# A change to a kernel

A Trainium2 kernel in raw Bass. Each change is traced through the code before it is run; then its result is given, and at the end why.

## The inputs

From the reference program:

~~~python
kernel_name = 'mk_gnn_resnorm_d2_gnn_r32_5ffcd7'
_drawn_inputs = setup_inputs
def setup_inputs(seed: int=0):
    np.random.seed(seed)
    _w = jnp.asarray
    def _rec_inputs():
        import jax
        import jax.numpy as jnp
        _gk = jax.random.key(seed)
        x = -0.000202 + 1 * jax.random.normal(jax.random.fold_in(_gk, 1), (3125, 128), jnp.float32)
        _s = jax.random.randint(jax.random.fold_in(_gk, 2), (50000,), 0, 3125, jnp.int32)
        _d = jax.random.randint(jax.random.fold_in(_gk, 3), (50000,), 0, 3125, jnp.int32)
        _loop = jnp.arange(3125, dtype=jnp.int32)
        src = jnp.concatenate([_s, _d, _loop])
        dst = jnp.concatenate([_d, _s, _loop])
        _o = jnp.argsort(dst, stable=True)
        src = src[_o]
        dst = dst[_o]
        return (x, src, dst)
    x, src, dst = _rec_inputs()
    def _L0_gnn_setup():
        import jax, jax.numpy as jnp
        import numpy as np
        K = 3
        ALPHA = 0.5
        key = jax.random.key(seed)
        k1, k2, k3, k4 = jax.random.split(key, 4)
        N, E, D_IN, D_OUT = (50000, 20000, 128, 128)
        h = jax.random.normal(k1, (N, D_IN), dtype=jnp.float32)
        W = jax.random.normal(k2, (D_OUT, D_IN), dtype=jnp.float32) * (1.0 / np.sqrt(D_IN))
        src = jax.random.randint(k3, (E,), 0, N, dtype=jnp.int64)
        dst = jax.random.randint(k4, (E,), 0, N, dtype=jnp.int64)
        return {'h': h, 'W': W, 'src': src, 'dst': dst}
    _L0_gnn_all = _L0_gnn_setup()
    _L0_gnn_in = {k: v for k, v in _L0_gnn_all.items() if k in ('W',)}
    del _L0_gnn_all
    def _L1_gnn_setup():
        import jax, jax.numpy as jnp
        import numpy as np
        N_NODES = 50000
        N_EDGES = 25000
        H = 128
        LN_EPS = 1e-05
        key = jax.random.key(seed)
        ks = jax.random.split(key, 8)
        x = jax.random.normal(ks[0], (N_NODES, H), dtype=jnp.float32)
        edge_index = jax.random.randint(ks[1], (2, N_EDGES), 0, N_NODES, dtype=jnp.int64)
        W1 = jax.random.normal(ks[2], (2 * H, H), dtype=jnp.float32) * 0.02
        b1 = jnp.zeros((H,), dtype=jnp.float32)
        W2 = jax.random.normal(ks[3], (H, 1), dtype=jnp.float32) * 0.02
        b2 = jnp.zeros((1,), dtype=jnp.float32)
        gamma = jnp.ones((H,), dtype=jnp.float32)
        beta = jnp.zeros((H,), dtype=jnp.float32)
        return {'x': x, 'edge_index': edge_index, 'W1': W1, 'b1': b1, 'W2': W2, 'b2': b2, 'gamma': gamma, 'beta': beta}
    _L1_gnn_all = _L1_gnn_setup()
    _L1_gnn_in = {k: v for k, v in _L1_gnn_all.items() if k in ('W1', 'b1', 'W2', 'b2', 'gamma', 'beta')}
    del _L1_gnn_all
    return {'x': x, 'src': src, 'dst': dst, 'L0_gnn_W': _L0_gnn_in['W'], 'L1_gnn_W1': _L1_gnn_in['W1'], 'L1_gnn_b1': _L1_gnn_in['b1'], 'L1_gnn_W2': _L1_gnn_in['W2'], 'L1_gnn_b2': _L1_gnn_in['b2'], 'L1_gnn_gamma': _L1_gnn_in['gamma'], 'L1_gnn_beta': _L1_gnn_in['beta']}
def setup_inputs(seed=0):
    import zlib
    import numpy as np
    out = dict(_drawn_inputs(seed))
    spreads = {'L1_gnn_b1': (0.0, 0.8), 'L1_gnn_gamma': (1.0, 0.2), 'L1_gnn_beta': (0.0, 0.1)}
    factors = {'L1_gnn_W1': 5.882, 'L1_gnn_W2': 5.657}
    for name, (base, spread) in spreads.items():
        noise = np.random.default_rng([zlib.crc32(name.encode()), seed]).standard_normal(out[name].shape)
        drawn = base * np.exp(spread * noise) if base else spread * noise
        out[name] = jnp.asarray(drawn.astype(out[name].dtype))
    for name, factor in factors.items():
        out[name] = (out[name] * factor).astype(out[name].dtype)
    return out
~~~

## The kernel

This version passes the check below. Parts that the changes do not touch are left out, as marked.

~~~python
import concourse.bass as bass
from concourse import mybir
from contextlib import ExitStack
def gnn_kernel(nc, x, src, dst, w0, w1, b1, w2, b2, gamma, beta, out):
    f32, i32 = mybir.dt.float32, mybir.dt.int32
    f16, f8 = mybir.dt.float16, mybir.dt.float8e4
    ALU, ACT = mybir.AluOpType, mybir.ActivationFunctionType
    ET = mybir.EngineType
    P = 128
    N, D = x.shape
    E = src.shape[0]
    NB = -(-N // P)
    NPAD = NB * P
    JW = 20
    CODES = NB * JW
    TPB = 4
    BPS = 4
    TPS = TPB * BPS
    BE = TPB * P
    SB = -(-E // (TPS * P))
    T = SB * TPS
    NBAT = SB * BPS
    TILES = -(-E // P)
    BATCHES = -(-TILES // TPB)
    TB = -(-T // P)
    QR = P // BPS
    LN_EPS = 1e-5
    USCALE = 32.0
    NM = 8
    ROUND_UP = 1.0308
    DEGREE_LIMIT = 63.0
    X_MAX, X_MIN = 16.0, 1.0 / 16
    GROUP = 5
    assert D == P and CODES <= 512 and NB % 2 == 1 and SB % 2 == 1 and N + QR <= NPAD and SB >= 5
    MAKER = "GGAGGGAGDGAGDGAG"
    PAIRS = ((2, 6), (10, 14))
    assert len(MAKER) == TPS and all(MAKER[i] == "A" for pair in PAIRS for i in pair)
    def tiles_in(n):
        return min(TPS, TILES - n * TPS) if isinstance(n, int) else TPS
    def tiles_of(b):
        return min(TPB, TILES - b * TPB) if isinstance(b, int) else TPB
    def batches_in(n):
        return min(BPS, BATCHES - n * BPS) if isinstance(n, int) else BPS
    def made(n, i):
        if MAKER[i] == "A":
            return n * len(PAIRS) + [i in pair for pair in PAIRS].index(True) + 1
        return n * MAKER.count(MAKER[i]) + MAKER[:i + 1].count(MAKER[i])
    ctx = ExitStack()
    with ctx:
        def sb(name, shape, dt):
            return ctx.enter_context(nc.sbuf_tensor(name, shape, dt))
        def sem(name):
            return ctx.enter_context(nc.semaphore(name))
        bank = [ctx.enter_context(nc.psum_tensor(f"bank{i}", [P, 512], f32)) for i in range(8)]
        src_table = nc.dram_tensor("src_table", (NPAD, 2 * D), f32, kind="Internal").ap()
        tgt_table = nc.dram_tensor("tgt_table", (NPAD, D), f32, kind="Internal").ap()
        xs = sb("xs", [P, NB, D], f32)
        hx_words = sb("hx", [P, max(NB * D, 3 * TB * P)], f32)
        hx = hx_words[:, 0:NB * D].rearrange("p (b k) -> p b k", k=D)
        ys_words = sb("ys", [P, max(NB * D, 2 * TB * P)], f32)
        ys = ys_words[:, 0:NB * D].rearrange("p (b k) -> p b k", k=D)
        UW = 2 * D + 2
        u0_words, u1_words = (sb(f"U{k}", [P, max(NB * UW // 2, 2 * TB * P + T)], f32) for k in range(2))
        U = [u[:, 0:NB * UW // 2].bitcast(f16).rearrange("p (b k) -> p b k", k=UW)
# ... lines 65 to 69 left out
        def carve(block, taken, sizes, dt=f32):
            words = 1
            for n in sizes:
                words *= n
            view = block[:, taken[0]:taken[0] + words]
            taken[0] += words
            view = view.bitcast(dt) if dt != f32 else view
            if len(sizes) == 1:
                return view
            if len(sizes) == 2:
                return view.rearrange("p (a b) -> p a b", b=sizes[1])
            return view.rearrange("p (a b c) -> p a b c", b=sizes[1], c=sizes[2])
        aggT = sb("aggT", [P, max(NPAD, 3 * TB * P)], f32)
        taken = [0]
        G = carve(region, taken, [2 * TPS, 2 * D])
# ... lines 85 to 88 left out
        S = [carve(region, taken, [TPB, D]) for _ in range(2)]
# ... lines 90 to 108 left out
        CODE, LOW, HIGH = range(3)
# ... lines 110 to 134 left out
        M = [sb(f"M{i}", [P, CODES], f16) for i in range(NM)]
        L = sb("L", [P, TPS, P], f16)
        H = [sb(f"H{i}", [P, NM, NB], f16) for i in range(TPS // NM)]
# ... lines 138 to 140 left out
        nout = sb("nout", [P, NB], f32)
        su = sb("su", [P, NB], f32)
        sh = sb("sh", [P, NB], f32)
        indeg = sb("indeg", [P, NB], f32)
        irt = sb("irt", [P, NB], f32)
        nin = sb("nin", [P, NB], f32)
        c1 = sb("c1", [P, NB], f32)
        c3 = sb("c3", [P, NB], f32)
        t1 = [sb(f"t1{i}", [P, D], f32) for i in range(2)]
        t2 = [sb(f"t2{i}", [P, D], f32) for i in range(2)]
# ... lines 151 to 176 left out
        x_loaded = sem("x_loaded")
# ... lines 178 to 187 left out
        base_ready = sem("base_ready")
        now_ready = sem("now_ready")
        code_ready = sem("code_ready")
        low_ready = {maker: sem(f"low_ready_{maker}") for maker in "DGA"}
        now_g_ready = sem("now_g_ready")
        now_a_ready = sem("now_a_ready")
        away_ready = sem("away_ready")
        hi_ready = sem("hi_ready")
        tile_done = sem("tile_done")
        carried = sem("carried")
        column_read = sem("column_read")
        staged = sem("staged")
        count_copied = sem("count_copied")
        outdeg_ready = sem("outdeg_ready")
        outroot_ready = sem("outroot_ready")
        u_ready = sem("u_ready")
        hop_psum = sem("hop_psum")
        hop_drained = sem("hop_drained")
        indeg_ready = sem("indeg_ready")
        inroot_ready = sem("inroot_ready")
        x3T_psum = sem("x3T_psum")
        x3T_ready = sem("x3T_ready")
        v_psum = sem("v_psum")
        var_ready = sem("var_ready")
        dev_ready = sem("dev_ready")
        y_ready = sem("y_ready")
        yT_psum = sem("yT_psum")
        yT_ready = sem("yT_ready")
        pq_psum = sem("pq_psum")
        p_ready = sem("p_ready")
        q_ready = sem("q_ready")
        y_tabled = sem("y_tabled")
        p_tabled = [sem(f"p_tabled{i}") for i in range(2)]
        q_tabled = [sem(f"q_tabled{i}") for i in range(2)]
# ... lines 222 to 261 left out
        block = ctx.enter_context(nc.Block())
        def chained(eng, name, before, length):
            done = [0]
            def link(ins=None):
                if ins is None:
                    assert done[0] == length, (name, done[0])
                    return
                done[0] += 1
                ins.then_inc(chain[name], 1)
                eng.wait_ge(chain[name], before + done[0])
            return link
        def load_four(engine, table, n, most):
            _, vals = nc.values_load_multi_w_load_instructions(
                table[0:1, bass.ds(n * BPS, BPS)], engines=[engine], min_val=0, max_val=most,
                skip_runtime_bounds_check_because="targets lie in 0..N-1, padding is N, places are clamped")
            return vals
        def in_pairs(eng, body, first, end, peeled=1):
            for n in range(first, first + peeled):
                body(n, n % 2)
            if end - first > peeled:
                with eng.Fori(first + peeled, end - 1, 2) as i:
                    body(i, 1)
                    body(i + 1, 0)
        def hold(eng, n):
            if not is_static(n):
                eng.nop(nofuse=True)
        def blk(a, b):
            return a[:, bass.ds(b, 1), :].rearrange("p o k -> p (o k)")
        def is_static(n):
            return isinstance(n, int)
        PASSES = OUT_DEGREE, IN_DEGREE, HOP1, HOP2, HOP3, ATTENTION = range(6)
        s_bank = [bank[b // 4][:, (b % 4) * D:(b % 4 + 1) * D] for b in range(NB)]
        def over_tiles(eng, body):
            body(0)
            with eng.Fori(1, TILES - 1, 1) as t:
                body(t)
            body(TILES - 1)
        def over_blocks(eng, body):
            body(0)
            with eng.Fori(1, NB - 1, 1) as b:
                body(b)
            body(NB - 1)
        def where_needed(eng):
            eng.wait_ge(flag_ready, 1)
            return eng.If(eng.value_load(flag[0:1, 0:1], min_val=0, max_val=1) > 0)
        HALVES = [(0, min(4, TB))] + ([(4, TB)] if TB > 4 else [])
        GROUPS = [(g, min(g + GROUP, NB)) for g in range(0, NB, GROUP)]
        def stores(p, end):
            return 16 * sum((min(e, N // P) > a) + (min(e, N // P) < e)
                            for g, (a, e) in enumerate(GROUPS[:end]) if g % 2 == p)
        @block.sync
        def _(sp):
# ... lines 314 to 356 left out
            def window(n, p):
# ... lines 358 to 366 left out
                for q in range(batches_in(n)):
                    at = n * (BPS * BE) + q * BE
                    size = min(E - at, BE) if is_static(n) else BE
                    if size > 0:
                        sp.dma_start(dstb[p][q * QR:(q + 1) * QR, 0:size],
                                     dst[bass.ds(at, size)].rearrange("(o e) -> o e", o=1)
                                     .broadcast_to([QR, size])).then_inc(win_loaded[p], 16)
            in_pairs(sp, window, 0, SB - 2, 3)
            window(SB - 2, 1)
            window(SB - 1, 0)
            for g, (b0, b_end) in enumerate(GROUPS):
                sp.wait_ge(res_ready, g + 1)
                whole = min(b_end, N // P)
                if whole > b0:
                    sp.dma_start(out[b0 * P:whole * P, :].rearrange("(b p) k -> p b k", p=P),
                                 res[g % 2][:, 0:whole - b0, :]).then_inc(stored[g % 2], 16)
                if whole < b_end:
                    sp.dma_start(out[whole * P:N, :], res[g % 2][0:N - whole * P, whole - b0, :])\
                      .then_inc(stored[g % 2], 16)
            for p in range(min(2, len(GROUPS))):
                sp.wait_ge(stored[p], stores(p, len(GROUPS)))
            with where_needed(sp):
                for k in range(3):
                    sp.wait_ge(s_features_ready, k + 1)
                    sp.dma_start(tgt_table.rearrange("(b p) k -> p b k", p=P), hx[:, :, :]).then_inc(s_tabled, 16)
                def general_tables(b):
                    sp.wait_ge(s_rows_ready, b + 1)
                    hold(sp, b)
                    here = bass.ds(b * P, P)
                    sp.dma_start(src_table[here, 0:D], Ps[0][:, :]).then_inc(s_rows_tabled, 16)
                    sp.dma_start(src_table[here, D:2 * D], t1[0][:, :]).then_inc(s_rows_tabled, 16)
                    sp.dma_start(tgt_table[here, :], Qs[0][:, :]).then_inc(s_rows_tabled, 16)
                over_blocks(sp, general_tables)
                def general_store(b):
                    sp.wait_ge(s_res_ready, b + 1)
                    hold(sp, b)
                    size = min(P, N - b * P) if is_static(b) else P
                    sp.dma_start(out[bass.ds(b * P, size), :], res[0][0:size, 0, :]).then_inc(s_stored, 16)
                over_blocks(sp, general_store)
                sp.wait_ge(s_stored, 16 * NB)
        @block.gpsimd
        def _(g):
            nc.gpsimd.memset(rows[:, 0, E // (P * P):TB, :], NPAD).then_inc(pads_set, 1)
            nc.gpsimd.memset(rows[:, 1, E // (P * P):TB, :], N).then_inc(pads_set, 1)
            nc.gpsimd.memset(xs[:, NB - 1, :], 0.0).then_inc(pads_set, 1)
            nc.gpsimd.memset(ident[:, :], 0.0).then_inc(ident_zero, 1)
            nc.gpsimd.iota(iota[:, :], pattern=[[1, 512]], base=0, channel_multiplier=0,
                           allow_small_or_imprecise_dtypes=True)
# ... lines 415 to 421 left out
            nc.gpsimd.affine_select(out=ident[:, :], in_=ident[:, :], compare_op=ALU.not_equal, fill=1.0,
                                    base=0, pattern=[[-1, P]], channel_multiplier=1).then_inc(consts_set, 1)
            nc.gpsimd.memset(region[:, 0:NB * NPAD // 4], 0.0).then_inc(count_zeroed, 1)
            g.wait_ge(base_ready, 1)
            def take(n, p):
                nc.gpsimd.tensor_copy(now_g[p][:, :], meta[:, bass.ds(n, 1), LOW, :].rearrange(
                    "p o t -> p (o t)")).then_inc(now_g_ready, 1)
            take(0, 0)
            def lows(n, p):
                g.wait_ge(now_g_ready, n + 1)
                mine = [i for i in range(tiles_in(n)) if MAKER[i] == "G"]
                for i in mine:
                    if not (is_static(n) and n == 0):
                        g.wait_ge(tile_done, n * TPS + i - TPS + 1)
                        hold(g, n)
                    nc.gpsimd.tensor_scalar(L[:, i, :], iota[:, 0:P], now_g[p][:, i:i + 1], None,
                                            ALU.is_equal).then_inc(low_ready["G"], 1)
                    if i == mine[len(mine) // 2] and not (is_static(n) and n == SB - 1):
                        if not (is_static(n) and n == 0):
                            g.wait_ge(low_ready["G"], n * MAKER.count("G"))
                        take(n + 1, 1 - p)
            in_pairs(g, lows, 0, SB - 2)
            lows(SB - 2, 1)
            lows(SB - 1, 0)
            nc.gpsimd.memset(aggT[:, 0:NPAD], 0.0).then_inc(sums_zeroed, 1)
            for p in range(2):
                g.wait_ge(p_tabled[p], 16 * ((NB + 1 - p) // 2))
            g.wait_ge(y_tabled, 16 * NB)
            def gather(n, p):
                if not (is_static(n) and n < 2):
                    for q in range(BPS):
                        g.wait_ge(gathered[p * BPS + q], 32 * (n - p))
                nc.gpsimd.tensor_copy(inow[p][:, :], idx[:, bass.ds(n * TPS, TPS)]).then_inc(inow_ready, 1)
                g.wait_ge(inow_ready, n + 1)
                for i in range(tiles_in(n)):
                    q = i // TPB
                    if i % TPB == 0 and not (is_static(n) and n < 2):
                        g.wait_ge(agg_psum, (n - 2) * BPS + q + 1)
                        hold(g, n)
                    nc.gpsimd.indirect_dma_start(
# ... lines 462 to 469 left out
            with where_needed(g):
                g.wait_ge(res_ready, len(GROUPS))
                nc.gpsimd.iota(s_node[:, :], pattern=[[1, NPAD]], base=0, channel_multiplier=0,
                               allow_small_or_imprecise_dtypes=True).then_inc(chain["s_set"], 1)
# ... lines 474 to 497 left out
        def _(dve):
# ... lines 499 to 505 left out
            nc.vector.tensor_copy(rowf[:, 0:2, :], ints[:, :, :]).then_inc(rowf_ready, 1)
            dve.wait_ge(colf_ready, 3 * len(HALVES))
            for k in range(3):
                nc.vector.memset(base[k][0:1, 0:4], 0)
# ... lines 510 to 534 left out
            def read_shared(b, at, q):
                if not (is_static(b) and b == 1):
                    dve.wait_ge(carried, b - 1)
                before = bank[(q - 1) % BPS][:, 0:CODES].rearrange("p (h j) -> p h j", j=JW)
                nc.vector.tensor_scalar(column[:, :, :], before[:, :, bass.ds(at, 1)],
                                        shared_is[:, bass.ds(b, 1)], None, ALU.mult).then_inc(column_read, 1)
            def add_shared(b, q):
                dve.wait_ge(tile_done, min((b + 1) * TPB, TILES) if is_static(b) else (b + 1) * TPB)
                dve.wait_ge(column_read, b)
                own = bank[q][:, 0:CODES].rearrange("p (h j) -> p h j", j=JW)[:, :, 0:1]
                nc.vector.tensor_tensor(own, own, column[:, :, :], ALU.add).then_inc(carried, 1)
            def take(n, p):
                nc.vector.tensor_copy(now[p][:, :, :], meta[:, bass.ds(n, 1), :, :].rearrange(
                    "p o a t -> p (o a) t")).then_inc(now_ready, 1)
# ... lines 549 to 589 left out
            def general_vector(dve):
# ... lines 591 to 599 left out
                def times(factor):
                    return factor[:, :].unsqueeze(2).broadcast_to([P, NB, D])
                for k in PASSES:
# ... lines 603 to 646 left out
                    if k == HOP3:
                        def node(b):
                            link = chained(dve, "s_nodes", b * 5, 5)
                            if not (is_static(b) and b == 0):
                                dve.wait_ge(s_rows_tabled, 48 * b)
                            nc.vector.tensor_copy(t2[0][:, :], blk(hx, b)).then_inc(s_asked, 1)
                            dve.wait_ge(s_served, 4 * b + 1)
                            nc.vector.tensor_copy(x3T[:, :], bank[7][:, 0:P]).then_inc(s_asked, 1)
                            dve.wait_ge(s_served, 4 * b + 2)
                            link(nc.vector.tensor_tensor(v[:, :], bank[7][:, 0:D], blk(xs, b), ALU.add))
                            link(normalise(link, 2 + b, t1[0][:, :]))
                            nc.vector.tensor_copy(blk(ys, b), t1[0][:, :]).then_inc(s_asked, 1)
                            dve.wait_ge(s_served, 4 * b + 3)
                            nc.vector.tensor_copy(yT[:, :], bank[7][:, 0:P]).then_inc(s_asked, 1)
                            dve.wait_ge(s_served, 4 * b + 4)
                            nc.vector.tensor_copy(Ps[0][:, :], bank[7][:, 0:D])
                            nc.vector.tensor_tensor(Qs[0][:, :], bank[7][:, D:2 * D], vec[:, B1, :], ALU.add)\
                              .then_inc(s_rows_ready, 1)
                        over_blocks(dve, node)
                link()
                def block(b):
                    link = chained(dve, "s_last", b * 11, 11)
                    if not (is_static(b) and b == 0):
                        dve.wait_ge(s_stored, 16 * b)
                    link(nc.vector.tensor_tensor(v[:, :], blk(s_sums, b), blk(ys, b), ALU.add))
                    link(normalise(link, 2 + NB + 2 * b, v[:, :]))
                    link(nc.vector.tensor_tensor(v[:, :], v[:, :], vec[:, GAMMA, :], ALU.mult))
                    link(nc.vector.tensor_tensor(v[:, :], v[:, :], vec[:, BETA, :], ALU.add))
                    link(nc.vector.tensor_tensor(v[:, :], v[:, :], blk(ys, b), ALU.add))
                    normalise(link, 3 + NB + 2 * b, res[0][:, 0, :]).then_inc(s_res_ready, 1)
                over_blocks(dve, block)
            def normalise(link, roots, to):
                link(nc.vector.bn_stats(bns[:, :], v[:, :]))
                hold(dve, roots)
                link(nc.vector.bn_aggr(mv[:, 0:2], bns[:, :]))
                nc.vector.tensor_copy(mv[:, 2:3], mv[:, 1:2]).then_inc(s_root_asked, 1)
                dve.wait_ge(s_root_ready, roots + 1)
                link(nc.vector.reciprocal(mv[:, 3:4], mv[:, 2:3]))
                return nc.vector.tensor_scalar(to, v[:, :], mv[:, 0:1], mv[:, 3:4], ALU.subtract, ALU.mult)
            dve.wait_ge(tile_done, TILES)
            nc.vector.tensor_scalar_max(deg[:, :], bank[4][:, 0:NB], 1.0).then_inc(outdeg_ready, 1)
            dve.wait_ge(outroot_ready, 1)
            link(nc.vector.reciprocal(nout[:, :], rt[:, :]))
            nc.vector.tensor_scalar(su[:, :], nout[:, :], USCALE, None, ALU.mult)
            link(nc.vector.tensor_scalar(sh[:, :], nout[:, :], 0.5 * USCALE, None, ALU.mult))
            dve.wait_ge(x_loaded, 32)
            def start(b, p):
                link = chained(dve, "start", b * 1, 1)
                nc.vector.tensor_scalar(blk(hx, b), blk(xs, b), sh[:, bass.ds(b, 1)], None, ALU.mult)
                link(nc.vector.tensor_scalar(blk(U[0], b)[:, 0:D], blk(xs, b), su[:, bass.ds(b, 1)], None,
                                             ALU.mult))
                nc.vector.scalar_tensor_tensor(out=blk(U[0], b)[:, D:2 * D], in0=blk(xs, b),
                                               scalar=su[:, bass.ds(b, 1)], in1=blk(U[0], b)[:, 0:D],
                                               op0=ALU.mult, op1=ALU.subtract).then_inc(u_ready, 1)
            in_pairs(dve, start, 0, NB)
            def scaled_sums(k, b, p, factor, plus, link):
                ps = bank[2 * (k % 2) + p]
                link(nc.vector.scalar_tensor_tensor(
                    out=t1[p][:, :], in0=ps[:, D:2 * D], scalar=factor, in1=plus, op0=ALU.mult, op1=ALU.add))
                nc.vector.scalar_tensor_tensor(
                    out=t2[p][:, :], in0=ps[:, 0:D], scalar=factor, in1=t1[p][:, :], op0=ALU.mult,
                    op1=ALU.add).then_inc(hop_drained, 1)
                dve.wait_ge(hop_drained, k * NB + b + 1)
            def split(k, b, p, link):
                u = blk(U[(k + 1) % 2], b)
                link(nc.vector.tensor_copy(u[:, 0:D], t2[p][:, :]))
                nc.vector.tensor_tensor(u[:, D:2 * D], t2[p][:, :], u[:, 0:D], ALU.subtract)\
                  .then_inc(u_ready, 1)
            def hop0(b, p):
                link = chained(dve, "hop0", b * 5, 5)
                here = bass.ds(b, 1)
                dve.wait_ge(hop_psum, b + 1)
                nc.vector.tensor_copy(indeg[:, here], bank[p][:, 2 * D:2 * D + 1]).then_inc(indeg_ready, 1)
                dve.wait_ge(inroot_ready, b + 1)
                link(nc.vector.tensor_scalar_max(nin[:, here], irt[:, here], 1.0))
                hold(dve, b)
                link(nc.vector.reciprocal(nin[:, here], nin[:, here]))
                nc.vector.tensor_scalar(c3[:, here], nin[:, here], 1.0 / USCALE, None, ALU.mult)
                link(nc.vector.scalar_tensor_tensor(out=c1[:, here], in0=nin[:, here], scalar=0.5,
                                                    in1=nout[:, here], op0=ALU.mult, op1=ALU.mult))
                scaled_sums(0, b, p, c1[:, here], blk(hx, b), link)
                split(0, b, p, link)
                link()
            def hop1(b, p):
                link = chained(dve, "hop1", b * 2, 2)
                dve.wait_ge(hop_psum, NB + b + 1)
                scaled_sums(1, b, p, c1[:, bass.ds(b, 1)], blk(hx, b), link)
                split(1, b, p, link)
                link()
            def hop2(c, p):
                drain, norm, product = c, c - 1, c - 3
                if not (is_static(c) and c >= NB):
                    link = chained(dve, "hop2", drain, 1)
                    dve.wait_ge(hop_psum, 2 * NB + drain + 1)
                    if not (is_static(c) and c < 2):
                        dve.wait_ge(x3T_psum, drain - 1)
                    scaled_sums(2, drain, p, c3[:, bass.ds(drain, 1)], blk(xs, drain), link)
                normed = not (is_static(c) and (c < 1 or c > NB))
                if normed:
                    link = chained(dve, "norm", norm * 3, 3)
                    dve.wait_ge(v_psum, norm + 1)
                    link(nc.vector.tensor_tensor(v[:, :], bank[5][:, 0:D], blk(xs, norm), ALU.add))
                    link(nc.vector.bn_stats(bns[:, :], v[:, :]))
                    hold(dve, c)
                    nc.vector.bn_aggr(mv[:, 0:2], bns[:, :]).then_inc(var_ready, 1)
                if not (is_static(c) and c < 3):
                    dve.wait_ge(p_ready, product + 1)
                    if not (is_static(c) and c < 5):
                        dve.wait_ge(q_tabled[1 - p], 8 * (product - (1 - p)))
                    nc.vector.tensor_tensor(Qs[1 - p][:, :], bank[6][:, D:2 * D], vec[:, B1, :], ALU.add)\
                      .then_inc(q_ready, 1)
                if normed:
                    dve.wait_ge(dev_ready, norm + 1)
                    link(nc.vector.reciprocal(mv[:, 3:4], mv[:, 2:3]))
                    nc.vector.tensor_scalar(blk(ys, norm), v[:, :], mv[:, 0:1], mv[:, 3:4], ALU.subtract,
                                            ALU.mult).then_inc(y_ready, 1)
                    dve.wait_ge(y_ready, norm + 1)
            dve.wait_ge(w_loaded, 16 * 7)
            in_pairs(dve, hop0, 0, NB)
            in_pairs(dve, hop1, 0, NB)
            for q in range(BPS):
                nc.vector.tensor_scalar(rowid[q * QR:(q + 1) * QR, :], basebc[q * QR:(q + 1) * QR, q:NBAT:BPS],
                                        place[q * QR:(q + 1) * QR, 0:1], float(-q * QR), ALU.add, ALU.add)
            in_pairs(dve, hop2, 0, NB, 5)
            for c in range(NB, NB + 3):
                hop2(c, c % 2)
            link = chained(dve, "verdict", 0, 4)
            nc.vector.memset(widest[:, NBAT - 1:NBAT], float(JW - 1))
            link(nc.vector.tensor_scalar_min(widest[:, 0:NBAT - 1], step_f[:, 1:NBAT], float(JW - 1)))
            link(nc.vector.tensor_tensor(
                beyond[:, :].rearrange("p (b t) -> p b t", t=TPB), jT[:, :].rearrange("p (b t) -> p b t", t=TPB),
                widest[:, :].unsqueeze(2).broadcast_to([P, NBAT, TPB]), ALU.subtract))
            AX = mybir.AxisListType
            nc.vector.tensor_reduce(excess[:, 0:1], beyond[:, :], AX.X, ALU.max)
# ... lines 781 to 788 left out
            def judge(link):
                nc.vector.tensor_reduce(excess[:, 3:4], largest[:, :], AX.X, ALU.max)
                link(nc.vector.tensor_reduce(excess[:, 4:5], largest[:, :], AX.X, ALU.min, negate=True))
                nc.vector.tensor_scalar(excess[:, 2:3], excess[:, 2:3], DEGREE_LIMIT, None, ALU.subtract)
                nc.vector.tensor_scalar(excess[:, 3:4], excess[:, 3:4], X_MAX, None, ALU.subtract)
                link(nc.vector.tensor_scalar(excess[:, 4:5], excess[:, 4:5], X_MIN, None, ALU.add))
                link(nc.vector.tensor_reduce(verdict[:, 0:1], excess[:, :], AX.X, ALU.max))
                link(nc.vector.tensor_scalar(verdict[:, 0:1], verdict[:, 0:1], 0.0, None, ALU.is_gt))
            judge(chained(dve, "verdict", 4, 4))
            nc.vector.tensor_copy(verdict_sums[:, :], verdict[:, :]).then_inc(verdict_ready, 1)
            def scores(n, p, q):
# ... lines 800 to 803 left out
                nc.vector.tensor_tensor(
                    S[q % 2][:, 0:m, :], bank[q % 2][:, 0:m * P].rearrange("p (t k) -> p t k", t=m),
                    G[:, p * TPS + q * TPB:p * TPS + q * TPB + m, 0:D], ALU.add).then_inc(s_done, 1)
                dve.wait_ge(s_done, b + 1)
                for i in range(m):
# ... lines 809 to 813 left out
            def weigh(n, p, q):
                b = n * BPS + q
                m = tiles_of(b)
                dve.wait_ge(w_ready, b + 1)
                if not (is_static(b) and b < 2):
                    dve.wait_ge(agg_psum, b - 1)
                nc.vector.tensor_tensor(
                    ohW[q % 2][:, 0:m, :], ohJ[p][:, q * TPB:q * TPB + m, :],
                    ws[q % 2][:, 0:m].unsqueeze(2).broadcast_to([P, m, JW]), ALU.mult).then_inc(ohw_ready, 1)
            def add_sums(b, q, first_target):
                dve.wait_ge(agg_psum, b + 1)
                if is_static(b) and b == 0:
                    dve.wait_ge(sums_zeroed, 1)
                else:
                    dve.wait_ge(agg_added, b)
                at = aggT[:, bass.ds(first_target, JW)]
                nc.vector.tensor_tensor(at, bank[2 + q % 2][:, 0:JW], at, ALU.add).then_inc(agg_added, 1)
            def attend(n, p):
                begin = is_static(n) and n == 0
# ... lines 833 to 865 left out
            def last(ins):
                done[0] += 1
                ins.then_inc(chain["last"], 1)
                return done[0]
# ... lines 870 to 913 left out
        def _(pe):
# ... lines 915 to 945 left out
            SLOTS = ((NB // 12, 2, 3), (2 * NB // 5, 0, 1), (3 * NB // 5, 3, 3), (NB - 2, 1, 1))
# ... lines 947 to 996 left out
            def target_part(n, p, q):
                b = n * BPS + q
                if q == 0:
                    pe.wait_ge(ohT_ready, n + 1)
                if not (is_static(b) and b < 2):
                    pe.wait_ge(s_done, b - 1)
                for i in range(tiles_of(b)):
                    z = nc.tensor.matmul(bank[q % 2][:, i * P:(i + 1) * P],
                                         ohT[p][q * QR:(q + 1) * QR, i * P:(i + 1) * P],
                                         qwin[p][q * QR:(q + 1) * QR, :], start=True, stop=True)
                z.then_inc(s_psum, 1)
            def sums(n, p, q):
                b = n * BPS + q
                m = tiles_of(b)
                pe.wait_ge(ohw_ready, b + 1)
                if not (is_static(b) and b < 2):
                    pe.wait_ge(agg_added, b - 1)
                for i in range(m):
                    z = nc.tensor.matmul(bank[2 + q % 2][:, 0:JW], G[:, p * TPS + q * TPB + i, D:2 * D],
                                         ohW[q % 2][:, i, :], start=i == 0, stop=i == m - 1)
                z.then_inc(agg_psum, 1)
            def attend(n, p):
                for q in range(batches_in(n)):
                    target_part(n, p, q)
                    if not (is_static(n) and n == 0 and q < 2):
                        sums(*((n, p, q - 2) if q >= 2 else (n - 1, 1 - p, q + BPS - 2)))
# ... lines 1023 to 1043 left out
                    def general_sums(t):
                        pe.wait_ge(s_hot_ready, k * TILES + t + 1)
                        if k in (HOP1, HOP2, HOP3):
                            pe.wait_ge(s_gathered[k - HOP1], 16 * (t + 1))
                        rhs = {OUT_DEGREE: one, IN_DEGREE: one, ATTENTION: s_rows[:, D:2 * D]}\
                            .get(k, s_rows[:, 0:D])
                        for b in range(NB):
                            z = nc.tensor.matmul(s_bank[b][:, 0:rhs.shape[1]], s_onehot[:, b * P:(b + 1) * P],
                                                 rhs[:, :], start=is_static(t) and t == 0 and b % 4 == 0,
                                                 stop=is_static(t) and t == TILES - 1
                                                 and (b % 4 == 3 or b == NB - 1))
                        z.then_inc(s_tile_done, 1)
# ... lines 1056 to 1074 left out
        def _(act):
            for a in range(3):
                for h, (k0, k1) in enumerate(HALVES):
                    act.wait_ge(colf_psum, a * len(HALVES) + h + 1)
                    nc.scalar.copy(colf[:, a, k0 * P:k1 * P], bank[2 * a + h][:, 0:(k1 - k0) * P])\
                      .then_inc(colf_ready, 1)
            act.wait_ge(base_psum, 1)
            nc.scalar.copy(basebc[:, :], bank[6][:, 0:NBAT]).then_inc(base_copied, 1)
            act.wait_ge(w0T_psum, 1)
            nc.scalar.mul(w0T[:, :], bank[7][:, 0:D], 0.5)
            act.wait_ge(base_ready, 1)
            act.wait_ge(consts_set, 1)
            def to_stage(b, q):
                if is_static(b) and b == BATCHES - 1:
                    act.wait_ge(carried, b)
                else:
                    act.wait_ge(column_read, b + 1)
                if not (is_static(b) and b < 2):
                    act.wait_ge(count_copied, b - 1)
                    hold(act, b)
                nc.scalar.activation(stage[q % 2][:, :, :],
                                     bank[q][:, 0:CODES].rearrange("p (h j) -> p h j", j=JW),
                                     ACT.Copy, scale=ROUND_UP, saturate=True).then_inc(staged, 1)
            def to_window(b, q, to):
                act.wait_ge(staged, b + 1)
                if is_static(b) and b == 0:
                    act.wait_ge(count_zeroed, 1)
                else:
                    act.wait_ge(count_copied, b)
                nc.scalar.copy(count_bytes[:, :, bass.ds(to, JW)], stage[q % 2][:, :, :].bitcast(u8))\
                  .then_inc(count_copied, 1)
            def take(n, p):
                nc.scalar.copy(now_a[p][:, :], meta[:, bass.ds(n, 1), LOW, :].rearrange("p o t -> p (o t)"))\
                  .then_inc(now_a_ready, 1)
            take(0, 0)
            def lows(n, p, k):
                pair = [i for i in PAIRS[k] if i < tiles_in(n)]
                if not pair:
                    return
                before = n * len(PAIRS) + k
                if not (is_static(before) and before == 0):
                    act.wait_ge(low_ready["A"], before)
                for m, i in enumerate(pair):
                    nc.scalar.activation(away[:, m, :], iota[:, 0:P], ACT.Square, bias=now_a[p][:, i:i + 1],
                                         scale=-1.0).then_inc(away_ready, 1)
                act.wait_ge(away_ready, 2 * before + len(pair))
                if not (is_static(n) and n == 0):
                    act.wait_ge(tile_done, n * TPS + pair[-1] - TPS + 1)
                step = PAIRS[k][1] - PAIRS[k][0]
                nc.scalar.activation(L[:, pair[0]:pair[-1] + 1:step, :], away[:, 0:len(pair), :], ACT.Relu,
                                     bias=one[:, 0:1], scale=-1.0).then_inc(low_ready["A"], 1)
            def lows_and_counts(n, p):
                first = load_four(ET.Activation, base[2], n, N)
                act.wait_ge(now_a_ready, n + 1)
                lows(n, p, 0)
                for q in range(tiles_in(n) // TPB):
# ... lines 1131 to 1134 left out
                    if q == 0:
                        lows(n, p, 1)
                        if not (is_static(n) and n == SB - 1):
                            if not (is_static(n) and n == 0):
                                act.wait_ge(away_ready, n * 2 * len(PAIRS))
                            take(n + 1, 1 - p)
            in_pairs(act, lows_and_counts, 0, SB - 2)
            lows_and_counts(SB - 2, 1)
            lows_and_counts(SB - 1, 0)
            for b in range((TILES - TPB) // TPB - 1, BATCHES):
                if b + 1 < BATCHES:
                    to_stage(b + 1, (b + 1) % BPS)
                to_window(b, b % BPS, act.value_load(base[2][0:1, b + 2:b + 3], min_val=0, max_val=N))
            act.wait_ge(outdeg_ready, 1)
            nc.scalar.sqrt(rt[:, :], deg[:, :]).then_inc(outroot_ready, 1)
            def in_root(b, p):
                act.wait_ge(indeg_ready, b + 1)
                nc.scalar.sqrt(irt[:, bass.ds(b, 1)], indeg[:, bass.ds(b, 1)]).then_inc(inroot_ready, 1)
            in_pairs(act, in_root, 0, NB)
            def node(c, p):
                if not (is_static(c) and c < 2):
                    act.wait_ge(yT_psum, c - 1)
                    if not (is_static(c) and c == 2):
                        act.wait_ge(pq_psum, c - 2)
                    hold(act, c)
                    nc.scalar.copy(yT[:, :], bank[7][:, 0:P]).then_inc(yT_ready, 1)
                if not (is_static(c) and c >= NB):
                    act.wait_ge(x3T_psum, c + 1)
                    if not (is_static(c) and c == 0):
                        act.wait_ge(v_psum, c)
                    hold(act, c)
                    nc.scalar.copy(x3T[:, :], bank[4][:, 0:P]).then_inc(x3T_ready, 1)
                if not (is_static(c) and (c < 1 or c > NB)):
                    act.wait_ge(var_ready, c)
                    nc.scalar.activation(mv[:, 2:3], mv[:, 1:2], ACT.Sqrt, bias=eps[:, 0:1]).then_inc(dev_ready, 1)
                if not (is_static(c) and c < 2):
                    act.wait_ge(pq_psum, c - 1)
                    if not (is_static(c) and c < 4):
                        act.wait_ge(p_tabled[p], 8 * (c - 2 - p))
                    nc.scalar.copy(Ps[p][:, :], bank[6][:, 0:D]).then_inc(p_ready, 1)
            in_pairs(act, node, 0, NB, 5)
            for c in (NB, NB + 1):
                node(c, c % 2)
            def sigmoids(n, p):
                for q in range(batches_in(n)):
                    b = n * BPS + q
                    m = tiles_of(b)
                    act.wait_ge(z_ready, b + 1)
                    if not (is_static(b) and b < 2):
                        act.wait_ge(ohw_ready, b - 1)
                    nc.scalar.activation(ws[q % 2][:, 0:m], zs[q % 2][:, 0:m], ACT.Sigmoid, bias=b2s[:, 0:1])\
                      .then_inc(w_ready, 1)
# ... lines 1187 to 1194 left out
            with where_needed(act):
                for k, (degrees, root) in enumerate(((deg, rt), (indeg, irt))):
                    act.wait_ge(s_drained, k + 1)
                    nc.scalar.sqrt(root[:, :], degrees[:, :]).then_inc(s_root_ready, 1)
                def general_root(i):
                    act.wait_ge(s_root_asked, i + 1)
                    nc.scalar.activation(mv[:, 2:3], mv[:, 2:3], ACT.Sqrt, bias=eps[:, 0:1])\
                      .then_inc(s_root_ready, 1)
# ... lines 1203 to 1205 left out
                def general_weight(t):
                    act.wait_ge(s_score_ready, t + 1)
                    nc.scalar.activation(ws[0][:, 0:1], zs[0][:, 0:1], ACT.Sigmoid, bias=b2s[:, 0:1])\
                      .then_inc(s_weight_ready, 1)
# ... lines 1210 to 1212 left out
_INS = ["x", "src", "dst", "L0_gnn_W", "L1_gnn_W1", "L1_gnn_b1", "L1_gnn_W2", "L1_gnn_b2",
        "L1_gnn_gamma", "L1_gnn_beta"]
def kernel(**inputs):
# ... lines 1216 to 1221 left out
    for name in _INS:
        a = _np.ascontiguousarray(inputs[name])
        arrays[f"in_{name}_dram"] = a
        args.append(nc.dram_tensor(f"in_{name}_dram", a.shape, _mybir.dt.from_np(a.dtype), kind="ExternalInput").ap())
    shape = inputs["x"].shape
    args.append(nc.dram_tensor("out_0_dram", shape, _mybir.dt.float32, kind="ExternalOutput").ap())
# ... lines 1228 to 1231 left out
~~~

## The check

Each version is built for the chip and then run in the instruction-level simulator with its race detector on. The run must end, and the outputs must be finite and agree with the reference within bounds. A version can fail by a data race, a semaphore race, a deadlock, NaN or inf, wrong values, a read of memory that it has not written, or a refusal by the build. The simulator fills memory that was never written with NaN and refuses most reads of bytes that still belong to an earlier tile.

## Change 1, to the kernel above

~~~diff
--- before.py
+++ after.py
@@ -200,10 +200,12 @@
         count_copied = sem("count_copied")
         outdeg_ready = sem("outdeg_ready")
         outroot_ready = sem("outroot_ready")
+        scales_ready = sem("scales_ready")
+        high_ready = sem("high_ready")
+        hx_ready = sem("hx_ready")
         u_ready = sem("u_ready")
         hop_psum = sem("hop_psum")
         hop_drained = sem("hop_drained")
-        indeg_ready = sem("indeg_ready")
         inroot_ready = sem("inroot_ready")
         x3T_psum = sem("x3T_psum")
         x3T_ready = sem("x3T_ready")
@@ -443,6 +445,12 @@
             in_pairs(g, lows, 0, SB - 2)
             lows(SB - 2, 1)
             lows(SB - 1, 0)
+            g.wait_ge(scales_ready, 1)
+            g.wait_ge(x_loaded, 32)
+            def scaled_x(b, p):
+                nc.gpsimd.tensor_scalar(blk(hx, b), blk(xs, b), sh[:, bass.ds(b, 1)], None, ALU.mult)\
+                  .then_inc(hx_ready, 1)
+            in_pairs(g, scaled_x, 0, NB)
             nc.gpsimd.memset(aggT[:, 0:NPAD], 0.0).then_inc(sums_zeroed, 1)
             for p in range(2):
                 g.wait_ge(p_tabled[p], 16 * ((NB + 1 - p) // 2))
@@ -688,13 +696,11 @@
             dve.wait_ge(outroot_ready, 1)
             link(nc.vector.reciprocal(nout[:, :], rt[:, :]))
             nc.vector.tensor_scalar(su[:, :], nout[:, :], USCALE, None, ALU.mult)
-            link(nc.vector.tensor_scalar(sh[:, :], nout[:, :], 0.5 * USCALE, None, ALU.mult))
+            nc.vector.tensor_scalar(sh[:, :], nout[:, :], 0.5 * USCALE, None, ALU.mult).then_inc(scales_ready, 1)
+            dve.wait_ge(scales_ready, 1)
             dve.wait_ge(x_loaded, 32)
             def start(b, p):
-                link = chained(dve, "start", b * 1, 1)
-                nc.vector.tensor_scalar(blk(hx, b), blk(xs, b), sh[:, bass.ds(b, 1)], None, ALU.mult)
-                link(nc.vector.tensor_scalar(blk(U[0], b)[:, 0:D], blk(xs, b), su[:, bass.ds(b, 1)], None,
-                                             ALU.mult))
+                dve.wait_ge(high_ready, b + 1)
                 nc.vector.scalar_tensor_tensor(out=blk(U[0], b)[:, D:2 * D], in0=blk(xs, b),
                                                scalar=su[:, bass.ds(b, 1)], in1=blk(U[0], b)[:, 0:D],
                                                op0=ALU.mult, op1=ALU.subtract).then_inc(u_ready, 1)
@@ -712,21 +718,38 @@
                 link(nc.vector.tensor_copy(u[:, 0:D], t2[p][:, :]))
                 nc.vector.tensor_tensor(u[:, D:2 * D], t2[p][:, :], u[:, 0:D], ALU.subtract)\
                   .then_inc(u_ready, 1)
-            def hop0(b, p):
-                link = chained(dve, "hop0", b * 5, 5)
-                here = bass.ds(b, 1)
-                dve.wait_ge(hop_psum, b + 1)
-                nc.vector.tensor_copy(indeg[:, here], bank[p][:, 2 * D:2 * D + 1]).then_inc(indeg_ready, 1)
-                dve.wait_ge(inroot_ready, b + 1)
-                link(nc.vector.tensor_scalar_max(nin[:, here], irt[:, here], 1.0))
-                hold(dve, b)
-                link(nc.vector.reciprocal(nin[:, here], nin[:, here]))
-                nc.vector.tensor_scalar(c3[:, here], nin[:, here], 1.0 / USCALE, None, ALU.mult)
-                link(nc.vector.scalar_tensor_tensor(out=c1[:, here], in0=nin[:, here], scalar=0.5,
-                                                    in1=nout[:, here], op0=ALU.mult, op1=ALU.mult))
-                scaled_sums(0, b, p, c1[:, here], blk(hx, b), link)
-                split(0, b, p, link)
-                link()
+            def hop0(c, p):
+                norms, features = not (is_static(c) and c >= NB), not (is_static(c) and c == 0)
+                here, last = bass.ds(c, 1), bass.ds(c - 1, 1)
+                link = chained(dve, "hop0", c * 2 + (not is_static(c) or c > 0), 3)
+                if norms:
+                    dve.wait_ge(inroot_ready, c + 1)
+                    nc.vector.tensor_tensor(t1[p][:, :], bank[p][:, 0:D], t1[p][:, :], ALU.add)\
+                      .then_inc(hop_drained, 1)
+                    norm = nc.vector.tensor_scalar_max(nin[:, here], irt[:, here], 1.0)
+                if features:
+                    dve.wait_ge(hx_ready, c)
+                    hold(dve, c)
+                    feature = nc.vector.scalar_tensor_tensor(
+                        out=t2[1 - p][:, :], in0=t1[1 - p][:, :], scalar=c1[:, last], in1=blk(hx, c - 1),
+                        op0=ALU.mult, op1=ALU.add)
+                link(feature if features else norm)
+                if norms:
+                    norm = nc.vector.reciprocal(nin[:, here], nin[:, here])
+                if features:
+                    u = blk(U[1], c - 1)
+                    feature = nc.vector.tensor_copy(u[:, 0:D], t2[1 - p][:, :])
+                link(feature if features else norm)
+                if norms:
+                    nc.vector.tensor_scalar(c3[:, here], nin[:, here], 1.0 / USCALE, None, ALU.mult)
+                    norm = nc.vector.scalar_tensor_tensor(out=c1[:, here], in0=nin[:, here], scalar=0.5,
+                                                          in1=nout[:, here], op0=ALU.mult, op1=ALU.mult)
+                if features:
+                    feature = nc.vector.tensor_tensor(u[:, D:2 * D], t2[1 - p][:, :], u[:, 0:D], ALU.subtract)
+                    feature.then_inc(u_ready, 1)
+                    dve.wait_ge(u_ready, NB + c)
+                else:
+                    link(norm)
             def hop1(b, p):
                 link = chained(dve, "hop1", b * 2, 2)
                 dve.wait_ge(hop_psum, NB + b + 1)
@@ -762,7 +785,8 @@
                                             ALU.mult).then_inc(y_ready, 1)
                     dve.wait_ge(y_ready, norm + 1)
             dve.wait_ge(w_loaded, 16 * 7)
-            in_pairs(dve, hop0, 0, NB)
+            in_pairs(dve, hop0, 0, NB, 3)
+            hop0(NB, NB % 2)
             in_pairs(dve, hop1, 0, NB)
             for q in range(BPS):
                 nc.vector.tensor_scalar(rowid[q * QR:(q + 1) * QR, :], basebc[q * QR:(q + 1) * QR, q:NBAT:BPS],
@@ -1147,10 +1171,21 @@
                 to_window(b, b % BPS, act.value_load(base[2][0:1, b + 2:b + 3], min_val=0, max_val=N))
             act.wait_ge(outdeg_ready, 1)
             nc.scalar.sqrt(rt[:, :], deg[:, :]).then_inc(outroot_ready, 1)
-            def in_root(b, p):
-                act.wait_ge(indeg_ready, b + 1)
-                nc.scalar.sqrt(irt[:, bass.ds(b, 1)], indeg[:, bass.ds(b, 1)]).then_inc(inroot_ready, 1)
-            in_pairs(act, in_root, 0, NB)
+            act.wait_ge(scales_ready, 1)
+            act.wait_ge(x_loaded, 32)
+            def high_part(b, p):
+                nc.scalar.activation(blk(U[0], b)[:, 0:D], blk(xs, b), ACT.Copy, scale=su[:, bass.ds(b, 1)])\
+                  .then_inc(high_ready, 1)
+            in_pairs(act, high_part, 0, NB)
+            def first_sums(b, p):
+                act.wait_ge(hop_psum, b + 1)
+                if not (is_static(b) and b < 2):
+                    act.wait_ge(hop_drained, b - 1)
+                    hold(act, b)
+                nc.scalar.copy(t1[p][:, :], bank[p][:, D:2 * D])
+                nc.scalar.copy(indeg[:, bass.ds(b, 1)], bank[p][:, 2 * D:2 * D + 1])
+                nc.scalar.sqrt(irt[:, bass.ds(b, 1)], bank[p][:, 2 * D:2 * D + 1]).then_inc(inroot_ready, 1)
+            in_pairs(act, first_sums, 0, NB, 3)
             def node(c, p):
                 if not (is_static(c) and c < 2):
                     act.wait_ge(yT_psum, c - 1)
~~~

### Trace

1. The diff, hunk by hunk.
- Semaphores: `scales_ready`, `high_ready` and `hx_ready` are new; `indeg_ready` is gone.
- GpSimd: after its `lows` it waits for `scales_ready` and `x_loaded`, then writes `hx` block by block, +1 `hx_ready` each. The `aggT` memset follows.
- DVE `start`: only the low half of `U[0]` remains. `sh` now raises `scales_ready`.
- DVE `hop0`: skewed. Trip c adds `bank[p]` to `t1[p]` and makes norms for c. It makes features for c-1 from `t1[1-p]`, `c1`, `hx` and `t2[1-p]` into `U[1]`.
- DVE driver: `in_pairs(dve, hop0, 0, NB, 3)`, then `hop0(NB, NB % 2)`.
- ACT: `in_root` becomes `high_part` (writes `U[0][:, 0:D]`) and `first_sums` (`t1[p]`, `indeg`, `irt` from `bank[p]`).

2. Numbers. N=3125 gives NB=25. DVE trips are 0, 1, 2 peeled, then pairs 3..24, then 25 with p=1. The parity p equals c%2 in each. ACT `first_sums` runs 0, 1, 2 and then pairs up to 24, with the same parity.

3. Does `scales_ready` cover `su` as well as `sh`? `su` is issued just before `sh` on the DVE, whose queue the Trainium skill gives as strict FIFO, and the increment sits on the later instruction. The skill warns that DVE order does not make a same-engine read safe, but the DVE itself waits `scales_ready`. ACT and GpSimd wait for it too. All three read the scales after that. Closed.

4. `hx` storage was reused from an earlier phase. The new writers start after `scales_ready`, which the DVE raises only after `tile_done` TILES and `outroot_ready`. That is the point after which the DVE itself used to write these blocks, so its knowledge passes through the semaphore. The overlay views are partly left out. `xs` is ready through `x_loaded` 32 on each reader.

5. Operands. The GpSimd `tensor_scalar` has SBUF input, SBUF output and a [P,1] fp32 scalar, so no PSUM is involved. ACT `Copy` takes a [P,1] `scale` pointer, which the Trainium skill allows for ACTIVATE. ACT reading `bank[p][:, D:2 * D]` into SBUF is legal. The DVE add has only one PSUM tensor input.

6. `U[0]` handover. ACT trip b raises `high_ready` to b+1; the DVE waits b+1, reads the high half, writes the low half and raises `u_ready`. The PE, following `u_ready`, has both halves through that chain.

7. `hop0` chain counts. c=0: before 0, three links, reaching 3. c=1: before 2+1=3, two links, reaching 5. c=2: before 5, reaching 7. A dynamic c gives 2c+1, so c=3 starts at 7. At c=25, before is 51, which is 3+2*24. Counts match. No call of `link()` tests the length 3.

8. `u_ready`. `start` leaves 25. c=1 raises it to 26 and waits NB+1=26; c=25 waits 50. `hop_drained`: one per c<25, so 25 at the end; `hop1` then waits 26 onward, as `scaled_sums` asks.

9. DVE dependencies inside a trip. The maximum writes `nin`, then the linked feature is later in the queue and its completion is awaited before the reciprocal. The reciprocal is likewise followed by the linked copy before `c3` and `c1`. `c1` is followed by the awaited `u_ready` increment (or by `link(norm)` at c=0) before the next trip reads it. `t2[1-p]` is linked before the copy, and the copied high half is linked before the subtraction. Closed.

10. `hx` reads: trip c waits `hx_ready` c, so block c-1 is written. c=25 waits 25, so all of `hop1` is covered.

11. Banks. ACT reads `bank[p]` three times, the last raising `inroot_ready`. The DVE waits c+1 before reading the same bank, so the two readers do not collide. The DVE raises `hop_drained` after its read. The PE's wait before reuse lies in the left-out `hop` lines; the ACT reads precede that increment.

12. Who may overwrite `t1[p]`? ACT trip b waits `act.wait_ge(hop_psum, b + 1)` and `act.wait_ge(hop_drained, b - 1)`. Take b=2, p=0: the second wait needs 1, raised by the DVE add of c=0 into `t1[0]`. But is that the last reader of `t1[0]`? No. The sum of block 0 is read again in trip c=1, p=1, by `in0=t1[1 - p][:, :]`, which is `t1[0]`, after that trip's own add. `nc.scalar.copy(t1[p][:, :], bank[p][:, D:2 * D])` at b=2 writes exactly those bytes.

13. Does another line order the feature read before that copy? The DVE's c=1 trip starts on `inroot_ready` 2, from ACT b=1. ACT goes straight on to b=2 and waits for nothing raised at or after the feature. The first signals after it are the chain count, known only to the DVE, and `u_ready` 26. `hop_psum` 3 comes from the PE's first-hop product of block 2, which consumes `U[0]` (25 `u_ready` counts) and needs `bank[0]` drained. Even a PE wait for `hop_drained` 2 would only cover c=1's add, issued before the feature. The exact PE wait is left out, but a first hop has no use for `u_ready` 26, the first block of `U[1]`.

14. Middle trip: b=12 waits `hop_drained` 11 (add of c=10), while c=11 reads `t1[0]` for block 10 and has still to wait `hx_ready` 11. The same gap exists. Last: b=24 waits 23, while c=23 reads `t1[0]` for block 22. It recurs at every b from 2 to 24, alternating between `t1[0]` and `t1[1]`.

15. Could this be a deadlock instead? ACT finishes `high_part` without needing the hop; the DVE `start` follows, then the PE, then `first_sums`. GpSimd needs only `scales_ready` and the load. No cycle is visible.

16. Weighing. Scales, chain counts, `hx` and banks close. The ACT overwrite of `t1[p]` against the DVE's delayed read is ordered by no printed line: `hop_drained` marks the add, while the scaled read comes one trip later. Timing may keep the values right, but the race detector should report the unordered pair first, at b=2 against c=1. The forecast is a data race on `t1`.

Verdict before the run: it fails with a data race (chance of passing: 9 in 100).

### Result

The version failed with a data race.

~~~text
RaceCondition: Single-core race (core 0)
WRITE(t10) without proper synchronization with prior op READ(t10) which is DVE instruction #1521, but this WRITE is only synchronized with DVE instructions through #1514.
Prior Instruction I-2061 : DVE TensorScalarPtr wait:S[hx_ready]>=1 out=[dt.float32@t20_set:[[128, 128], [1, 128]]] in=[dt.float32@t10_set:[[128, 128], [1, 128]], dt.float32@c1_set:[[25, 128], [1, 1]], dt.float32@hx_set:[[3200, 128], [1, 128]]] op0=AluOpType.mult reverse0=False op1=AluOpType.add reverse1=False apply_transpose=False is_tensor_scalar_addr=False is_scalar_tensor_tensor=True is_tensor_tensor_scan=False negate_second_output=False  update:S[chain_hop0]++1
Current Instruction I-8207 : ACT TensorCopy wait:S[hop_drained]>=1 out=[dt.float32@t10_set:[[128, 128], [1, 128]]] in=[dt.float32@bank0_set+128:[[512, 128], [1, 128]]] 
~~~

## Trying a fix

Step 12 found this: ACT's copy at b=2 writes `t1[0]` after `hop_drained>=1`, covering DVE through #1514; the feature of trip c=1, DVE #1521, still reads it. The repair must wait for that feature; its own `chain_hop0` increment, number 2b, marks the read.

~~~diff
--- before.py
+++ after.py
@@ -1181,5 +1181,5 @@
                 act.wait_ge(hop_psum, b + 1)
                 if not (is_static(b) and b < 2):
-                    act.wait_ge(hop_drained, b - 1)
+                    act.wait_ge(chain["hop0"], 2 * b)
                     hold(act, b)
                 nc.scalar.copy(t1[p][:, :], bank[p][:, D:2 * D])
~~~

Trip c=b-1 starts its chain at 2b-1 and its feature raises it to 2b: 4 for b=2, 48 for b=24. The feature follows the add of block b-2, so both are covered. It needs only ACT through b-1 and `hx_ready` b-1, so no cycle appears. The risk is a second fault in later hops or in the left-out PE waits, which this race hid. Chance of passing: 85 in 100.

The patched version passed the check.

The run confirms that the patched version is free of the reported race and ends with right values; it was not run on a chip. The patch cures the fault: the count 2b is raised by the last reader of `t1[p]` itself. ACT's copy for b now also waits for the add and feature of trip b-1, and through them for `hx_ready` b-1.

## Why change 1 failed

A wait covers only work up to the increment that it meets, so a buffer may be refilled only behind its last read. The rule comes from the message and the code. In the kernel before change 1 the DVE wrote and read `t1` itself, with `link` waits between.

A chip could be harmed: the Trainium skill's architecture page calls unsynced concurrent access to the same memory a real hazard. Not run.

The trace in hindsight. The forecast was right. Step 12 decided it by asking for the last reader of `t1[0]` rather than the first, and step 13 found no printed signal that ordered the pair. Steps 12 and 13 hold. Step 4 rested partly on left-out views, and steps 11 and 13 on the left-out `hop` wait. The failing run settles step 13's doubt for b=2: the PE path did not order the pair. It stopped there, so it did not test step 14's later trips or step 15. The patched version ran to the end and passed, which agrees with step 15 that no deadlock arises and with the counts of steps 7 and 8.

To carry over. When a loop is skewed so that a double-buffered value is read again one trip later, recheck the waits by which another engine reuses that buffer: one of them must meet an increment raised by the last read or ordered after it, not only one raised by the first use.
